# A change to a kernel

A Trainium2 kernel in Tile for eight cores. Each change is traced through the code before it is run; then its result is given, and at the end why.

## The inputs

From the reference program:

~~~python
kernel_name = 'mk_cond_resid_d4_seqx_r2_5446cb'
~~~

The reference program's inputs, by name, type and shape, before any split over the cores:

~~~text
x: bfloat16 [32, 128, 2048]
cond_128: bfloat16 [32, 128]
fside_S_0: bfloat16 [128]
L0_cond_weight: bfloat16 [128, 32, 9]
L0_cond_c_weight: bfloat16 [128, 128]
L1_cond_W0: bfloat16 [128, 128]
L1_cond_b0: bfloat16 [128]
L1_cond_W1: bfloat16 [128, 128]
L1_cond_b1: bfloat16 [128]
L1_cond_W2: bfloat16 [128, 8]
L1_cond_b2: bfloat16 [8]
L1_cond_weight: bfloat16 [8, 128, 128, 1]
L1_cond_bias_k: bfloat16 [8, 128]
L2_cond_W0: bfloat16 [128, 128]
L2_cond_b0: bfloat16 [128]
L2_cond_W1: bfloat16 [128, 128]
L2_cond_b1: bfloat16 [128]
L2_cond_W2: bfloat16 [128, 8]
L2_cond_b2: bfloat16 [8]
L2_cond_weight: bfloat16 [8, 128, 128, 1]
L2_cond_bias_k: bfloat16 [8, 128]
L3_cond_weight: bfloat16 [128, 32, 9]
L3_cond_c_weight: bfloat16 [128, 128]
~~~

## The kernel

This version passes the check below.

~~~python
from concourse import mybir
from concourse.libnrt import PhysicalAddress, logical_to_physical_core_id
import concourse.replica_groups as rg
BF = mybir.dt.bfloat16
F32 = mybir.dt.float32
ACT = mybir.ActivationFunctionType
ALU = mybir.AluOpType
AX = mybir.AxisListType
XA = 104
Z_CUTS = [0, 102, 230, 371, 512]
JOBS = [(0, Z_CUTS[k], Z_CUTS[k + 1]) for k in range(4)] + [(b, lo, hi) for b in (1, 2, 3) for lo, hi in ((0, 255), (255, 512))]
ENG = mybir.EngineType
def input_shard_spec():
    b = ("core_a", "core_b", "hbm")
    return {"x": (b, None, None), "cond_128": (b, None)}
def kernel(tc, ins, outs):
    nc = tc.nc
    out = outs[0]
    NB = 4
    with (
        tc.sbuf_pool(name="const", bufs=1) as cp,
        tc.sbuf_pool(name="work", bufs=2) as wp,
        tc.psum_pool(name="pss", bufs=3) as pss,
        tc.psum_pool(name="psm", bufs=5) as psm,
        nc.allow_non_contiguous_dma(reason="small transposed loads"),
    ):
      with tc.manual_schedule(engines={ENG.PE, ENG.DVE, ENG.Activation, ENG.Pool, ENG.SP}):
        V_, A_ = "V", "A"
        cT = cp.tile([128, NB], BF, name="cT")
        W0 = [cp.tile([128, 128], BF, name=f"W0_{l}") for l in (0, 1)]
        W1 = [cp.tile([128, 128], BF, name=f"W1_{l}") for l in (0, 1)]
        KW = [cp.tile([128, 8, 128], BF, name=f"KW_{l}") for l in (0, 1)]
        br0 = [cp.tile([1, 128], BF, name=f"br0_{l}") for l in (0, 1)]
        br1 = [cp.tile([1, 128], BF, name=f"br1_{l}") for l in (0, 1)]
        bk = [cp.tile([128, 128], BF, name=f"bk_{l}") for l in (0, 1)]
        W2 = cp.tile([128, 2, 8], BF, name="W2")
        br2 = cp.tile([1, 2, 8], BF, name="br2")
        craw = [cp.tile([128, 288], BF, name=f"craw{i}") for i in range(2)]
        cw = [cp.tile([128, 128], BF, name=f"cw{i}") for i in range(2)]
        frow = cp.tile([1, 128], BF, name="frow")
        xs = [cp.tile([128, 2048], BF, name=f"x{b}") for b in range(NB)]
        ident = cp.tile([128, 128], BF, name="ident")
        ones = cp.tile([1, 128], BF, name="ones")
        onesm = cp.tile([128, 128], BF, name="onesm")
        warm = cp.tile([128, 512], BF, name="warm")
        dummy = cp.tile([128, 8], F32, name="dummy")
        wpad = [cp.tile([128, 16, 32], BF, name=f"wpad{i}") for i in range(2)]
        S = cp.tile([128, 8, 128], BF, name="S")
        xp = [cp.tile([128, 4, 514], BF, name=f"xp{i}") for i in range(2)]
        x3 = [cp.tile([128, 4, 514], BF, name=f"x3{i}") for i in range(2)]
        yt = [cp.tile([128, 4, 512], BF, name=f"y{i}") for i in range(2)]
        eyes = cp.tile([128, 32], BF, name="eyes")
        R = cp.tile([128, 16], BF, name="R")
        own = cp.tile([128, 8], F32, name="own")
        irep = cp.tile([128, 4, 128], BF, name="irep")
        TT = [cp.tile([128, 12, 128], BF, name=f"TT{i}") for i in range(2)]
        VB = cp.tile([128, 8], F32, name="VB")
        Z = [cp.tile([128, 2048], BF, name=f"z{b}") for b in range(NB)]
        L = lambda l, n: ins[f"L{l + 1}_cond_{n}"]
        def load(eng, t, s):
            eng.dma_start(out=t, in_=s)
        nc.vector.memset(ident[:], 0.0)
        nc.vector.memset(warm[:], 0.0)
        nc.vector.memset(dummy[:], 0.0)
        nc.scalar.activation(out=dummy[:, 0:4], in_=dummy[:, 4:8], func=ACT.Gelu)
        for l in (0, 1):
            load(nc.gpsimd, br0[l][:], L(l, "b0")[:].unsqueeze(0))
        for l in (0, 1):
            load(nc.gpsimd, br1[l][:], L(l, "b1")[:].unsqueeze(0))
        for l in (0, 1):
            load(nc.gpsimd, br2[:, l, :], L(l, "b2")[:].unsqueeze(0))
        nc.vector.memset(ones[:], 1.0)
        nc.vector.memset(onesm[:], 1.0)
        for i in (0, 1):
            nc.vector.memset(wpad[i][:], 0.0)
            nc.vector.memset(bk[i][:], 0.0)
        nc.gpsimd.affine_select(out=ident[:], in_=ident[:], compare_op=ALU.not_equal, fill=1.0, base=0,
                                pattern=[[-1, 128]], channel_multiplier=1)
        load(nc.gpsimd, frow[:], ins["fside_S_0"][:].unsqueeze(0))
        for l in (0, 1):
            load(nc.gpsimd, bk[l][0:128:16, :], L(l, "bias_k")[:, :])
        load(nc.sync, cT[:], ins["cond_128"][:, :].rearrange("b d -> d b"))
        for l in (0, 1):
            load(nc.sync, W0[l][:], L(l, "W0")[:, :])
        for l in (0, 1):
            load(nc.sync, W1[l][:], L(l, "W1")[:, :])
        for l in (0, 1):
            load(nc.sync, W2[:, l, :], L(l, "W2")[:, :])
        load(nc.sync, craw[0][:], ins["L0_cond_weight"][:, :, :].rearrange("o i t -> o (i t)"))
        load(nc.sync, xs[0][:, 0:4 * XA], ins["x"][0, :, 0:4 * XA])
        for l in (0, 1):
            load(nc.sync, KW[l][:], L(l, "weight")[:, :, :, :].rearrange("k (r j) i one -> (k r) j (i one)", j=8))
        load(nc.sync, cw[0][:], ins["L0_cond_c_weight"][:, :])
        load(nc.sync, craw[1][:], ins["L3_cond_weight"][:, :, :].rearrange("o i t -> o (i t)"))
        load(nc.sync, xs[0][:, 4 * XA:2048], ins["x"][0, :, 4 * XA:2048])
        nc.vector.memset(S[:], 0.0)
        for t in xp + x3:
            nc.vector.memset(t[:, :, 0:514:513], 0.0)
        with nc.allow_low_precision("exact 0/1 sum"):
            nc.vector.reduce_sum(out=eyes[:], in_=ident[:].rearrange("p (g i) -> p i g", g=4), axis=AX.X)
        def evac(e, o, i, bias=None):
            if e == V_:
                if bias is None:
                    nc.vector.tensor_copy(out=o, in_=i)
                else:
                    nc.vector.tensor_scalar(out=o, in0=i, scalar1=bias, scalar2=None, op0=ALU.add)
            elif bias is None:
                nc.scalar.copy(out=o, in_=i)
            else:
                nc.scalar.activation(out=o, in_=i, func=ACT.Identity, bias=bias)
        def fill_a(i):
            nc.vector.tensor_copy(out=wpad[i][:, 3:12, :], in_=craw[i][:].rearrange("o (i t) -> o t i", t=9))
        def fill_b(i):
            nc.vector.tensor_tensor(out=wpad[i][:, 7, :], in0=wpad[i][:, 7, :], in1=eyes[:], op=ALU.add)
        def toeplitz_mm(i, s4):
            ps = psm.tile([128, 512], F32, name="ps_m")
            for s in range(4):
                si = 4 * s4 + s
                nc.tensor.matmul(ps[:, 128 * s:128 * s + 128], lhsT=wpad[i][:, si:si + 4, :], rhs=ident[:],
                                 start=True, stop=True)
            return ps
        def toeplitz_evac(i, s4, ps, e):
            evac(e, TT[i][:, 4 * s4:4 * s4 + 4, :], ps[:].rearrange("p (a b) -> p a b", a=4))
        cwT = [cp.tile([128, 128], BF, name=f"cwT{i}") for i in (0, 1)]
        def context_mm(i):
            ps = pss.tile([128, 512], F32, name="ps_s")
            nc.tensor.matmul(ps[:, 0:128], lhsT=cw[i][:], rhs=ident[:], start=True, stop=True)
            return ps
        def context_evac(i, ps, e):
            evac(e, cwT[i][:], ps[:, 0:128])
        def context(i):
            context_fin(i, context_acc(i))
        def context_acc(i):
            ps2 = psm.tile([128, 512], F32, name="ps_m")
            nc.tensor.matmul(ps2[:, 0:4], lhsT=cwT[i][:], rhs=cT[:], start=True, stop=False)
            nc.tensor.matmul(ps2[:, 0:4], lhsT=frow[:], rhs=ones[:, 0:4], start=False, stop=True)
            return ps2
        def context_fin(i, ps2):
            nc.vector.tensor_copy(out=VB[:, 4 * i:4 * i + 4], in_=ps2[:, 0:4])
        def groups(n):
            k = 4 if n <= 128 else 2 if n <= 256 else 1
            return [list(range(s, s + k)) for s in range(0, 4, k)]
        def conv(b, i, src, dst, m0, m1, engs, pre=None):
            n = m1 - m0
            for gi, ql in enumerate(groups(n)):
                ps = psm.tile([128, 512], F32, name="ps_m")
                for s, q in enumerate(ql):
                    for j in (-1, 0, 1):
                        for g in range(4):
                            sl = slice(32 * g, 32 * g + 32)
                            nc.tensor.matmul(ps[sl, s * n:s * n + n], lhsT=TT[i][:, 4 * j - q + 7, sl],
                                             rhs=src[:, g, 1 + m0 + j:1 + m1 + j], start=(j == -1), stop=(j == 1))
                if pre is not None:
                    pre()
                evac(engs[gi % len(engs)], dst[:, ql[0]:ql[-1] + 1, m0:m1],
                     ps[:, 0:len(ql) * n].rearrange("p (q m) -> p q m", m=n), bias=VB[:, 4 * i + b:4 * i + b + 1])
        def stage_0(b, m0, m1, engs):
            conv(b, 0, xp[b % 2], yt[b % 2], m0, m1, engs)
        def stage_3(b, m0, m1, engs, pre=None):
            conv(b, 1, x3[b % 2], Z[b][:].rearrange("c (m q) -> c q m", q=4), m0, m1, engs, pre)
        def quads(w, src, a0, a1, gs=range(4)):
            n = a1 - a0
            for gi, gl in enumerate(groups(n)):
                if gi not in gs:
                    continue
                ps = psm.tile([128, 512], F32, name="ps_m")
                for s, g in enumerate(gl):
                    for p in range(4):
                        nc.tensor.matmul(ps[32 * p:32 * p + 32, s * n:s * n + n], lhsT=w[:, 32 * g:32 * g + 32],
                                         rhs=src[:, p, a0:a1], start=True, stop=True)
                yield gl, ps
        def stage_T(b, a0, a1, engs, gs=range(4)):
            n = a1 - a0
            for gi, (gl, ps) in enumerate(quads(ident, xs[b][:].rearrange("c (m p) -> c p m", p=4), a0, a1, gs)):
                evac(engs[gi % len(engs)], xp[b % 2][:, gl[0]:gl[-1] + 1, 1 + a0:1 + a1],
                     ps[:, 0:len(gl) * n].rearrange("p (g m) -> p g m", m=n))
        def stage_M(b, a0, a1, engs):
            n = a1 - a0
            for gi, (gl, ps) in enumerate(quads(MT[b], yt[b % 2], a0, a1)):
                e = engs[gi % len(engs)]
                if e == V_ and len(gl) > 1:
                    nc.vector.tensor_tensor(
                        out=x3[b % 2][:, gl[0]:gl[-1] + 1, 1 + a0:1 + a1],
                        in0=ps[:, 0:len(gl) * n].rearrange("p (g m) -> p g m", m=n),
                        in1=U[b][:, gl[0]:gl[-1] + 1].unsqueeze(2).to_broadcast([128, len(gl), n]), op=ALU.add)
                else:
                    for s, g in enumerate(gl):
                        evac(e, x3[b % 2][:, g, 1 + a0:1 + a1], ps[:, s * n:s * n + n], bias=U[b][:, g:g + 1])
        MT = [None] * NB
        U = [None] * NB
        N1 = [None] * NB
        A2 = [None] * NB
        PU = [None] * NB
        UN = [None] * NB
        WS = [[None, None] for _ in range(NB)]
        def maps_ws(b, eng, ls):
            for l in ls:
                w = wp.tile([128, 8, 128], BF, name=f"ws{l}")
                eng.tensor_scalar(out=w[:], in0=KW[l][:], scalar1=eo[:, 4 * l + b:4 * l + b + 1], scalar2=None,
                                  op0=ALU.mult)
                WS[b][l] = w
        PA = [None] * NB
        PB = [None] * NB
        def maps_a1(b):
            PA[b] = pss.tile([128, 512], F32, name="ps_s")
            for j in range(8):
                nc.tensor.matmul(PA[b][:, 0:128], lhsT=S[:, j, :], rhs=WS[b][0][:, j, :], start=(j == 0), stop=(j == 7))
        def maps_a2(b, norm=True):
            PB[b] = pb = pss.tile([128, 512], F32, name="ps_s")
            for j in range(8):
                nc.tensor.matmul(pb[:, 0:128], lhsT=WS[b][1][:, j, :], rhs=S[:, j, :], start=(j == 0), stop=(j == 7))
            if norm:
                maps_n(b)
        def maps_n(b):
            pa = PA[b]
            N1[b] = wp.tile([128, 128], BF, name="n1")
            A2[b] = wp.tile([128, 128], BF, name="a2")
            nc.vector.scalar_tensor_tensor(out=N1[b][:], in0=pa[:, 0:128], scalar=rs[:, b:b + 1], in1=ident[:],
                                           op0=ALU.mult, op1=ALU.add)
            nc.scalar.activation(out=A2[b][:], in_=PB[b][:, 0:128], func=ACT.Copy, scale=rs[:, 4 + b:5 + b])
        def maps_compose(b):
            pm = PU[b] = pss.tile([128, 512], F32, name="ps_s")
            nc.tensor.matmul(pm[:, 0:128], lhsT=N1[b][:], rhs=A2[b][:], start=True, stop=False)
            nc.tensor.matmul(pm[:, 0:128], lhsT=N1[b][:], rhs=ident[:], start=False, stop=True)
            nc.tensor.matmul(pm[:, 128:129], lhsT=A2[b][:], rhs=abb[:, b:b + 1], start=True, stop=False)
            nc.tensor.matmul(pm[:, 128:129], lhsT=ident[:], rhs=abb[:, 4 + b:5 + b], start=False, stop=True)
            MT[b] = wp.tile([128, 128], BF, name="mt")
            UN[b] = wp.tile([128, 1], BF, name="un")
            nc.vector.tensor_copy(out=MT[b][:], in_=pm[:, 0:128])
            nc.vector.tensor_copy(out=UN[b][:], in_=pm[:, 128:129])
        def maps_u_mm(b):
            pu = PU[b]
            for g in range(4):
                nc.tensor.matmul(pu[:, 132 + g:133 + g], lhsT=irep[:, g, :], rhs=UN[b][:], start=True, stop=True)
        def maps_u_evac(b):
            pu = PU[b]
            U[b] = wp.tile([128, 4], F32, name="u")
            nc.vector.tensor_copy(out=U[b][:], in_=pu[:, 132:136])
        wps = psm.tile([128, 512], F32, name="ps_m")
        def filler(*ns):
            for n in ns:
                nc.tensor.matmul(wps[:, 0:n], lhsT=warm[:, 0:128], rhs=warm[:, 0:n], start=True, stop=True)
        filler(512, 512, 512, 512, 512)
        def mlp_layer(W, br, rhs, name, fill_n):
            ps = pss.tile([128, 512], F32, name="ps_s")
            for l in (0, 1):
                r = rhs[:, 0:4] if rhs.shape[1] == 4 else rhs[:, 4 * l:4 * l + 4]
                nc.tensor.matmul(ps[:, 4 * l:4 * l + 4], lhsT=W[l][:], rhs=r, start=True, stop=False)
                if l == 1:
                    filler(*fill_n)
                nc.tensor.matmul(ps[:, 4 * l:4 * l + 4], lhsT=br[l][:], rhs=ones[:, 0:4], start=False, stop=True)
            h = cp.tile([128, 2, 4], BF, name=name)
            nc.scalar.activation(out=h[:].rearrange("p l b -> p (l b)"), in_=ps[:, 0:8], func=ACT.Gelu)
            return h
        h1 = mlp_layer(W0, br0, cT, "h1", ())
        filler(512)
        h2 = mlp_layer(W1, br1, h1[:].rearrange("p l b -> p (l b)"), "h2", ())
        filler(512)
        nc.scalar.activation(out=dummy[:, 0:4], in_=h2[:, 0, :], func=ACT.Exp)
        hw = cp.tile([128, 2, 4, 8], BF, name="hw")
        nc.vector.tensor_tensor(out=hw[:], in0=h2[:].unsqueeze(3).to_broadcast([128, 2, 4, 8]),
                                in1=W2[:].unsqueeze(2).to_broadcast([128, 2, 4, 8]), op=ALU.mult)
        psl = pss.tile([128, 512], F32, name="ps_s")
        pl3 = psl[:, 0:64].rearrange("p (c k) -> p c k", k=8)
        nc.tensor.matmul(psl[:, 0:64], lhsT=onesm[:], rhs=hw[:].rearrange("p l b k -> p (l b k)"), start=True, stop=False)
        filler(256)
        nc.tensor.matmul(psl[:, 0:64], lhsT=ones[:], rhs=br2[:].unsqueeze(2).to_broadcast([1, 2, 4, 8]),
                         start=False, stop=True)
        fill_a(0)
        with nc.allow_low_precision("exact 0/1 sum"):
            nc.vector.reduce_sum(out=R[:], in_=ident[:].rearrange("p (k r) -> p r k", k=8), axis=AX.X)
        for j in range(8):
            nc.gpsimd.tensor_copy(out=S[:, j, :].rearrange("p (r jj) -> p r jj", jj=8)[:, :, j], in_=R[:])
        load(nc.gpsimd, cw[1][:], ins["L3_cond_c_weight"][:, :])
        fill_b(0)
        mx = cp.tile([128, 8], F32, name="mx")
        lg = cp.tile([128, 8, 8], F32, name="lg")
        ex = cp.tile([128, 8, 8], F32, name="ex")
        exo = cp.tile([128, 8, 8], F32, name="exo")
        eo = cp.tile([128, 8], F32, name="eo")
        eob = cp.tile([128, 8], BF, name="eob")
        sm = cp.tile([128, 8], F32, name="sm")
        rs = cp.tile([128, 8], F32, name="rs")
        abb = cp.tile([128, 8], BF, name="abb")
        nc.vector.reduce_max(out=mx[:], in_=pl3, axis=AX.X)
        nc.vector.tensor_tensor(out=lg[:], in0=pl3, in1=mx[:].unsqueeze(2).to_broadcast([128, 8, 8]), op=ALU.subtract)
        nc.vector.reduce_sum(out=own[:], in_=ident[:].rearrange("p (k r) -> p k r", k=8), axis=AX.X)
        nc.scalar.activation(out=ex[:], in_=lg[:], func=ACT.Exp)
        nc.vector.tensor_tensor(out=exo[:], in0=ex[:], in1=own[:].unsqueeze(1).to_broadcast([128, 8, 8]), op=ALU.mult)
        nc.vector.reduce_sum(out=sm[:], in_=ex[:], axis=AX.X)
        nc.vector.reduce_sum(out=eo[:], in_=exo[:], axis=AX.X)
        nc.vector.reciprocal(out=rs[:], in_=sm[:])
        nc.gpsimd.tensor_copy(out=eob[:], in_=eo[:])
        nc.gpsimd.tensor_copy(out=irep[:].rearrange("c g (p o) -> c g p o", p=4),
                              in_=ident[:].rearrange("c (g o) -> c g o", g=4).unsqueeze(2).to_broadcast([128, 4, 4, 32]))
        AV, VA = (A_, V_), (V_, A_)
        stage_T(0, 0, XA, (A_,))
        for s4 in range(3):
            toeplitz_evac(0, s4, toeplitz_mm(0, s4), A_)
        filler(256)
        ps_c0 = context_mm(0)
        maps_ws(0, nc.vector, (0, 1))
        context_evac(0, ps_c0, A_)
        for b in (1, 2, 3):
            load(nc.scalar, xs[b][:], ins["x"][b])
        maps_a1(0)
        ps_v0 = context_acc(0)
        fill_a(1)
        fill_b(1)
        context_fin(0, ps_v0)
        maps_a2(0, False)
        psb = pss.tile([128, 512], F32, name="ps_s")
        for l in (0, 1):
            nc.tensor.matmul(psb[:, 4 * l:4 * l + 4], lhsT=bk[l][:], rhs=eob[:, 4 * l:4 * l + 4], start=True, stop=True)
        maps_n(0)
        abn = cp.tile([128, 8], F32, name="abn")
        nc.vector.tensor_tensor(out=abn[:], in0=psb[:, 0:8], in1=rs[:], op=ALU.mult)
        stage_0(0, 0, XA - 1, (A_,))
        ps_c1 = context_mm(1)
        nc.vector.tensor_copy(out=abb[:, 0:4], in_=abn[:, 0:4])
        nc.vector.tensor_tensor(out=abb[:, 4:8], in0=abn[:, 0:4], in1=abn[:, 4:8], op=ALU.add)
        context_evac(1, ps_c1, V_)
        maps_compose(0)
        for s4 in (0, 1):
            toeplitz_evac(1, s4, toeplitz_mm(1, s4), A_)
        maps_u_mm(0)
        maps_u_evac(0)
        stage_M(0, 0, XA - 1, (V_,))
        context(1)
        stage_T(0, XA, 512, (V_, V_, A_, A_), gs=(0,))
        toeplitz_evac(1, 2, toeplitz_mm(1, 2), A_)
        stage_T(0, XA, 512, (V_, V_, A_, A_), gs=(1, 2, 3))
        stage_3(0, 0, XA - 2, (A_,))
        stage_0(0, XA - 1, Z_CUTS[2] + 1, (A_,))
        stage_T(1, 0, 512, AV, gs=(0, 1))
        stage_M(0, XA - 1, Z_CUTS[2] + 1, (V_,))
        maps_ws(1, nc.vector, (0,))
        stage_T(1, 0, 512, AV, gs=(2, 3))
        maps_a1(1)
        stage_3(0, Z_CUTS[1], Z_CUTS[2], (A_,))
        maps_ws(1, nc.vector, (1,))
        stage_0(0, Z_CUTS[2] + 1, 512, AV)
        maps_a2(1)
        stage_M(0, Z_CUTS[2] + 1, 512, VA)
        maps_compose(1)
        stage_3(0, Z_CUTS[2], Z_CUTS[3], AV)
        stage_3(0, Z_CUTS[3], 512, AV)
        for b in (1, 2, 3):
            stage_0(b, 0, 256, AV)
            if b > 1:
                maps_compose(b)
            stage_0(b, 256, 512, AV)
            maps_u_mm(b)
            maps_u_evac(b)
            stage_M(b, 0, 256, VA)
            if b < 3:
                stage_T(b + 1, 0, 512, AV, gs=(0, 1))
            stage_M(b, 256, 512, VA)
            stage_3(b, 0, 255, AV)
            if b < 3:
                maps_ws(b + 1, nc.vector, (0, 1))
                stage_T(b + 1, 0, 512, AV, gs=(2, 3))
            stage_3(b, 255, 512, AV)
            if b < 3:
                maps_a1(b + 1)
                maps_a2(b + 1)
        jobs = []
        for b, m0, m1 in JOBS:
            jobs.append((b, 4 * m0, 4 * m1))
        nj = len(jobs)
        GR = ((1,), (2, 3), (4, 5), (6, 7))
        recv = [[cp.tile([128, len(g), c1 - c0], BF, name=f"r{gi}_{j}") for j, (b, c0, c1) in enumerate(jobs)]
                for gi, g in enumerate(GR)]
        slot = lambda r, j: recv[r // 2][j][:, r - GR[r // 2][0], :]
        outr = out.rearrange("(r b) c n -> b c r n", b=NB)
        with tc.collective(replica_groups=[list(range(8))], shared_outs=[t[:] for l in recv for t in l],
                           sems=7 * nj) as cc:
            for arm in tc.SwitchCoreId([mybir.EngineType.Pool, mybir.EngineType.SP], n=128):
                r = arm.logical % 8
                tphys = logical_to_physical_core_id(arm.logical - r)
                pa = PhysicalAddress.from_phys(tphys)
                if r == 0:
                    cc.wait_entry_barrier(synchronizes=[recv[0][0][:]])
                    def store_own(j):
                        b, c0, c1 = jobs[j]
                        nc.sync.dma_start(out=out[b, :, c0:c1], in_=Z[b][:, c0:c1])
                    for j, (b, c0, c1) in enumerate(jobs):
                        store_own(j)
                        for gi, g in enumerate(GR):
                            for q in g:
                                cc.wait_inc(cc.sems[(q - 1) * nj + j], 16 if q < 4 else 8, acquire=[slot(q, j)])
                            nc.sync.dma_start(out=outr[b, :, g[0]:g[-1] + 1, c0:c1], in_=recv[gi][j][:])
                else:
                    mask = rg.get_dma_mask_from_physical(arm.pa.phys, tphys)
                    for j, (b, c0, c1) in enumerate(jobs):
                        cc.remote_dma(slot(r, j), Z[b][:, c0:c1], remote_sem=cc.sems[(r - 1) * nj + j],
                                      pid=pa.pnc, routing_id=pa.rid, dma_engine_mask=mask)
~~~

## The check

Each version is built for the chip and then run in the instruction-level simulator with its race detector on. The run must end, and the outputs must be finite and agree with the reference within bounds. A version can fail by a data race, a semaphore race, a deadlock, NaN or inf, wrong values, a read of memory that it has not written, or a refusal by the build. The simulator fills memory that was never written with NaN and refuses most reads of bytes that still belong to an earlier tile. Tile gives a tile its slot at its first write; tiles of one tag take their slots in the order in which the code first writes them, while other ready work may be reordered; a deadlock over slots is found when the kernel is built.

## Change 1, to the kernel above

~~~diff
--- before.py
+++ after.py
@@ -7,8 +7,8 @@
 ALU = mybir.AluOpType
 AX = mybir.AxisListType
 XA = 104
-Z_CUTS = [0, 102, 230, 371, 512]
-JOBS = [(0, Z_CUTS[k], Z_CUTS[k + 1]) for k in range(4)] + [(b, lo, hi) for b in (1, 2, 3) for lo, hi in ((0, 255), (255, 512))]
+Z_CUTS = [0, 102, 307, 512]
+JOBS = [(0, Z_CUTS[k], Z_CUTS[k + 1]) for k in range(3)] + [(b, lo, hi) for b in (1, 2, 3) for lo, hi in ((0, 255), (255, 512))]
 ENG = mybir.EngineType
 def input_shard_spec():
     b = ("core_a", "core_b", "hbm")
@@ -45,7 +45,7 @@
         warm = cp.tile([128, 512], BF, name="warm")
         dummy = cp.tile([128, 8], F32, name="dummy")
         wpad = [cp.tile([128, 16, 32], BF, name=f"wpad{i}") for i in range(2)]
-        S = cp.tile([128, 8, 128], BF, name="S")
+        E = cp.tile([128, 2, 4, 16], BF, name="E")
         xp = [cp.tile([128, 4, 514], BF, name=f"xp{i}") for i in range(2)]
         x3 = [cp.tile([128, 4, 514], BF, name=f"x3{i}") for i in range(2)]
         yt = [cp.tile([128, 4, 512], BF, name=f"y{i}") for i in range(2)]
@@ -92,8 +92,10 @@
             load(nc.sync, KW[l][:], L(l, "weight")[:, :, :, :].rearrange("k (r j) i one -> (k r) j (i one)", j=8))
         load(nc.sync, cw[0][:], ins["L0_cond_c_weight"][:, :])
         load(nc.sync, craw[1][:], ins["L3_cond_weight"][:, :, :].rearrange("o i t -> o (i t)"))
+        load(nc.sync, cw[1][:], ins["L3_cond_c_weight"][:, :])
         load(nc.sync, xs[0][:, 4 * XA:2048], ins["x"][0, :, 4 * XA:2048])
-        nc.vector.memset(S[:], 0.0)
+        for b in (1, 2):
+            load(nc.sync, xs[b][:], ins["x"][b])
         for t in xp + x3:
             nc.vector.memset(t[:, :, 0:514:513], 0.0)
         with nc.allow_low_precision("exact 0/1 sum"):
@@ -123,7 +125,7 @@
             evac(e, TT[i][:, 4 * s4:4 * s4 + 4, :], ps[:].rearrange("p (a b) -> p a b", a=4))
         cwT = [cp.tile([128, 128], BF, name=f"cwT{i}") for i in (0, 1)]
         def context_mm(i):
-            ps = pss.tile([128, 512], F32, name="ps_s")
+            ps = psm.tile([128, 512], F32, name="ps_m")
             nc.tensor.matmul(ps[:, 0:128], lhsT=cw[i][:], rhs=ident[:], start=True, stop=True)
             return ps
         def context_evac(i, ps, e):
@@ -176,66 +178,63 @@
                      ps[:, 0:len(gl) * n].rearrange("p (g m) -> p g m", m=n))
         def stage_M(b, a0, a1, engs):
             n = a1 - a0
-            for gi, (gl, ps) in enumerate(quads(MT[b], yt[b % 2], a0, a1)):
+            for gi, (gl, ps) in enumerate(quads(MT[:, b, :], yt[b % 2], a0, a1)):
                 e = engs[gi % len(engs)]
                 if e == V_ and len(gl) > 1:
                     nc.vector.tensor_tensor(
                         out=x3[b % 2][:, gl[0]:gl[-1] + 1, 1 + a0:1 + a1],
                         in0=ps[:, 0:len(gl) * n].rearrange("p (g m) -> p g m", m=n),
-                        in1=U[b][:, gl[0]:gl[-1] + 1].unsqueeze(2).to_broadcast([128, len(gl), n]), op=ALU.add)
+                        in1=U[:, b, gl[0]:gl[-1] + 1].unsqueeze(2).to_broadcast([128, len(gl), n]), op=ALU.add)
                 else:
                     for s, g in enumerate(gl):
-                        evac(e, x3[b % 2][:, g, 1 + a0:1 + a1], ps[:, s * n:s * n + n], bias=U[b][:, g:g + 1])
-        MT = [None] * NB
-        U = [None] * NB
-        N1 = [None] * NB
-        A2 = [None] * NB
-        PU = [None] * NB
-        UN = [None] * NB
-        WS = [[None, None] for _ in range(NB)]
-        def maps_ws(b, eng, ls):
-            for l in ls:
-                w = wp.tile([128, 8, 128], BF, name=f"ws{l}")
-                eng.tensor_scalar(out=w[:], in0=KW[l][:], scalar1=eo[:, 4 * l + b:4 * l + b + 1], scalar2=None,
-                                  op0=ALU.mult)
-                WS[b][l] = w
-        PA = [None] * NB
-        PB = [None] * NB
-        def maps_a1(b):
-            PA[b] = pss.tile([128, 512], F32, name="ps_s")
+                        evac(e, x3[b % 2][:, g, 1 + a0:1 + a1], ps[:, s * n:s * n + n], bias=U[:, b, g:g + 1])
+        N1T = cp.tile([128, 4, 128], BF, name="N1T")
+        A2T = cp.tile([128, 4, 128], BF, name="A2T")
+        N1 = cp.tile([128, 4, 128], BF, name="N1")
+        MT = cp.tile([128, 4, 128], BF, name="MT")
+        UN = cp.tile([128, 4], BF, name="UN")
+        U = cp.tile([128, 4, 4], F32, name="U")
+        PA = [None, None]
+        def maps_mix(l):
+            PA[l] = pss.tile([128, 512], F32, name="ps_s")
             for j in range(8):
-                nc.tensor.matmul(PA[b][:, 0:128], lhsT=S[:, j, :], rhs=WS[b][0][:, j, :], start=(j == 0), stop=(j == 7))
-        def maps_a2(b, norm=True):
-            PB[b] = pb = pss.tile([128, 512], F32, name="ps_s")
-            for j in range(8):
-                nc.tensor.matmul(pb[:, 0:128], lhsT=WS[b][1][:, j, :], rhs=S[:, j, :], start=(j == 0), stop=(j == 7))
-            if norm:
-                maps_n(b)
-        def maps_n(b):
-            pa = PA[b]
-            N1[b] = wp.tile([128, 128], BF, name="n1")
-            A2[b] = wp.tile([128, 128], BF, name="a2")
-            nc.vector.scalar_tensor_tensor(out=N1[b][:], in0=pa[:, 0:128], scalar=rs[:, b:b + 1], in1=ident[:],
-                                           op0=ALU.mult, op1=ALU.add)
-            nc.scalar.activation(out=A2[b][:], in_=PB[b][:, 0:128], func=ACT.Copy, scale=rs[:, 4 + b:5 + b])
-        def maps_compose(b):
-            pm = PU[b] = pss.tile([128, 512], F32, name="ps_s")
-            nc.tensor.matmul(pm[:, 0:128], lhsT=N1[b][:], rhs=A2[b][:], start=True, stop=False)
-            nc.tensor.matmul(pm[:, 0:128], lhsT=N1[b][:], rhs=ident[:], start=False, stop=True)
-            nc.tensor.matmul(pm[:, 128:129], lhsT=A2[b][:], rhs=abb[:, b:b + 1], start=True, stop=False)
-            nc.tensor.matmul(pm[:, 128:129], lhsT=ident[:], rhs=abb[:, 4 + b:5 + b], start=False, stop=True)
-            MT[b] = wp.tile([128, 128], BF, name="mt")
-            UN[b] = wp.tile([128, 1], BF, name="un")
-            nc.vector.tensor_copy(out=MT[b][:], in_=pm[:, 0:128])
-            nc.vector.tensor_copy(out=UN[b][:], in_=pm[:, 128:129])
-        def maps_u_mm(b):
-            pu = PU[b]
+                nc.tensor.matmul(PA[l][:, 64 * j:64 * j + 64], lhsT=KW[l][:, j, :],
+                                 rhs=E[:, l].rearrange("p b r -> p (b r)"), start=True, stop=True)
+        def mix(l, b):
+            return PA[l][:].rearrange("i (j b r) -> i b r j", j=8, b=4)[:, b]
+        def maps_norm(b):
+            split = lambda t: t.rearrange("i (r j) -> i r j", j=8)
+            nc.vector.scalar_tensor_tensor(out=split(N1T[:, b, :]), in0=mix(0, b), scalar=rs[:, b:b + 1],
+                                           in1=split(ident[:]), op0=ALU.mult, op1=ALU.add)
+            nc.scalar.activation(out=split(A2T[:, b, :]), in_=mix(1, b), func=ACT.Copy, scale=rs[:, 4 + b:5 + b])
+        def maps_turn(b0, b1, e):
+            pt = psm.tile([128, 512], F32, name="ps_m")
+            n = 128 * (b1 - b0)
+            for b in range(b0, b1):
+                nc.tensor.matmul(pt[:, 128 * (b - b0):128 * (b - b0) + 128], lhsT=N1T[:, b, :], rhs=ident[:],
+                                 start=True, stop=True)
+            evac(e, N1[:, b0:b1, :].rearrange("p b i -> p (b i)"), pt[:, 0:n])
+        def maps_compose(b0, b1):
+            pm = pss.tile([128, 512], F32, name="ps_s")
+            n = 128 * (b1 - b0)
+            for b in range(b0, b1):
+                c = slice(128 * (b - b0), 128 * (b - b0) + 128)
+                nc.tensor.matmul(pm[:, c], lhsT=N1[:, b, :], rhs=A2T[:, b, :], start=True, stop=False)
+                nc.tensor.matmul(pm[:, c], lhsT=N1[:, b, :], rhs=ident[:], start=False, stop=True)
+            for b in range(b0, b1):
+                c = slice(384 + b, 385 + b)
+                nc.tensor.matmul(pm[:, c], lhsT=A2T[:, b, :], rhs=abb[:, b:b + 1], start=True, stop=False)
+                nc.tensor.matmul(pm[:, c], lhsT=ident[:], rhs=abb[:, 4 + b:5 + b], start=False, stop=True)
+            nc.vector.tensor_copy(out=MT[:, b0:b1, :].rearrange("p b i -> p (b i)"), in_=pm[:, 0:n])
+            nc.vector.tensor_copy(out=UN[:, b0:b1], in_=pm[:, 384 + b0:384 + b1])
+            return pm
+        def maps_u_mm(b0, b1, pm):
             for g in range(4):
-                nc.tensor.matmul(pu[:, 132 + g:133 + g], lhsT=irep[:, g, :], rhs=UN[b][:], start=True, stop=True)
-        def maps_u_evac(b):
-            pu = PU[b]
-            U[b] = wp.tile([128, 4], F32, name="u")
-            nc.vector.tensor_copy(out=U[b][:], in_=pu[:, 132:136])
+                nc.tensor.matmul(pm[:, 400 + 4 * g + b0:400 + 4 * g + b1], lhsT=irep[:, g, :], rhs=UN[:, b0:b1],
+                                 start=True, stop=True)
+        def maps_u_evac(b0, b1, pm):
+            nc.vector.tensor_copy(out=U[:, b0:b1, :].rearrange("p b g -> p g b"),
+                                  in_=pm[:, 400:416].rearrange("p (g b) -> p g b", b=4)[:, :, b0:b1])
         wps = psm.tile([128, 512], F32, name="ps_m")
         def filler(*ns):
             for n in ns:
@@ -269,9 +268,6 @@
         fill_a(0)
         with nc.allow_low_precision("exact 0/1 sum"):
             nc.vector.reduce_sum(out=R[:], in_=ident[:].rearrange("p (k r) -> p r k", k=8), axis=AX.X)
-        for j in range(8):
-            nc.gpsimd.tensor_copy(out=S[:, j, :].rearrange("p (r jj) -> p r jj", jj=8)[:, :, j], in_=R[:])
-        load(nc.gpsimd, cw[1][:], ins["L3_cond_c_weight"][:, :])
         fill_b(0)
         mx = cp.tile([128, 8], F32, name="mx")
         lg = cp.tile([128, 8, 8], F32, name="lg")
@@ -290,6 +286,8 @@
         nc.vector.reduce_sum(out=sm[:], in_=ex[:], axis=AX.X)
         nc.vector.reduce_sum(out=eo[:], in_=exo[:], axis=AX.X)
         nc.vector.reciprocal(out=rs[:], in_=sm[:])
+        nc.vector.tensor_tensor(out=E[:].rearrange("p l b r -> p (l b) r"), in0=eo[:].unsqueeze(2).to_broadcast([128, 8, 16]),
+                                in1=R[:].unsqueeze(1).to_broadcast([128, 8, 16]), op=ALU.mult)
         nc.gpsimd.tensor_copy(out=eob[:], in_=eo[:])
         nc.gpsimd.tensor_copy(out=irep[:].rearrange("c g (p o) -> c g p o", p=4),
                               in_=ident[:].rearrange("c (g o) -> c g o", g=4).unsqueeze(2).to_broadcast([128, 4, 4, 32]))
@@ -297,73 +295,66 @@
         stage_T(0, 0, XA, (A_,))
         for s4 in range(3):
             toeplitz_evac(0, s4, toeplitz_mm(0, s4), A_)
-        filler(256)
+        maps_mix(0)
         ps_c0 = context_mm(0)
-        maps_ws(0, nc.vector, (0, 1))
+        maps_mix(1)
         context_evac(0, ps_c0, A_)
-        for b in (1, 2, 3):
-            load(nc.scalar, xs[b][:], ins["x"][b])
-        maps_a1(0)
+        maps_norm(0)
+        psb = psm.tile([128, 512], F32, name="ps_m")
+        for l in (0, 1):
+            nc.tensor.matmul(psb[:, 4 * l:4 * l + 4], lhsT=bk[l][:], rhs=eob[:, 4 * l:4 * l + 4], start=True, stop=True)
         ps_v0 = context_acc(0)
         fill_a(1)
+        maps_turn(0, 1, V_)
+        context_fin(0, ps_v0)
         fill_b(1)
-        context_fin(0, ps_v0)
-        maps_a2(0, False)
-        psb = pss.tile([128, 512], F32, name="ps_s")
-        for l in (0, 1):
-            nc.tensor.matmul(psb[:, 4 * l:4 * l + 4], lhsT=bk[l][:], rhs=eob[:, 4 * l:4 * l + 4], start=True, stop=True)
-        maps_n(0)
         abn = cp.tile([128, 8], F32, name="abn")
         nc.vector.tensor_tensor(out=abn[:], in0=psb[:, 0:8], in1=rs[:], op=ALU.mult)
         stage_0(0, 0, XA - 1, (A_,))
         ps_c1 = context_mm(1)
         nc.vector.tensor_copy(out=abb[:, 0:4], in_=abn[:, 0:4])
         nc.vector.tensor_tensor(out=abb[:, 4:8], in0=abn[:, 0:4], in1=abn[:, 4:8], op=ALU.add)
+        pm0 = maps_compose(0, 1)
+        toeplitz_evac(1, 0, toeplitz_mm(1, 0), A_)
+        t1 = toeplitz_mm(1, 1)
+        maps_u_mm(0, 1, pm0)
+        maps_u_evac(0, 1, pm0)
         context_evac(1, ps_c1, V_)
-        maps_compose(0)
-        for s4 in (0, 1):
-            toeplitz_evac(1, s4, toeplitz_mm(1, s4), A_)
-        maps_u_mm(0)
-        maps_u_evac(0)
+        toeplitz_evac(1, 1, t1, A_)
         stage_M(0, 0, XA - 1, (V_,))
         context(1)
         stage_T(0, XA, 512, (V_, V_, A_, A_), gs=(0,))
         toeplitz_evac(1, 2, toeplitz_mm(1, 2), A_)
         stage_T(0, XA, 512, (V_, V_, A_, A_), gs=(1, 2, 3))
         stage_3(0, 0, XA - 2, (A_,))
-        stage_0(0, XA - 1, Z_CUTS[2] + 1, (A_,))
+        load(nc.scalar, xs[3][:], ins["x"][3])
+        Y1 = Z_CUTS[2] + 1
+        stage_0(0, XA - 1, Y1, AV)
+        stage_0(0, Y1, 512, AV)
+        stage_M(0, XA - 1, Y1, VA)
         stage_T(1, 0, 512, AV, gs=(0, 1))
-        stage_M(0, XA - 1, Z_CUTS[2] + 1, (V_,))
-        maps_ws(1, nc.vector, (0,))
+        stage_3(0, Z_CUTS[1], Z_CUTS[2], AV)
+        for b in (1, 2, 3):
+            maps_norm(b)
+        stage_M(0, Y1, 512, VA)
+        maps_turn(1, 4, A_)
         stage_T(1, 0, 512, AV, gs=(2, 3))
-        maps_a1(1)
-        stage_3(0, Z_CUTS[1], Z_CUTS[2], (A_,))
-        maps_ws(1, nc.vector, (1,))
-        stage_0(0, Z_CUTS[2] + 1, 512, AV)
-        maps_a2(1)
-        stage_M(0, Z_CUTS[2] + 1, 512, VA)
-        maps_compose(1)
-        stage_3(0, Z_CUTS[2], Z_CUTS[3], AV)
-        stage_3(0, Z_CUTS[3], 512, AV)
+        stage_3(0, Z_CUTS[2], 512, AV)
+        pm1 = maps_compose(1, 4)
         for b in (1, 2, 3):
             stage_0(b, 0, 256, AV)
-            if b > 1:
-                maps_compose(b)
+            if b == 1:
+                maps_u_mm(1, 4, pm1)
+                maps_u_evac(1, 4, pm1)
             stage_0(b, 256, 512, AV)
-            maps_u_mm(b)
-            maps_u_evac(b)
             stage_M(b, 0, 256, VA)
             if b < 3:
                 stage_T(b + 1, 0, 512, AV, gs=(0, 1))
             stage_M(b, 256, 512, VA)
             stage_3(b, 0, 255, AV)
             if b < 3:
-                maps_ws(b + 1, nc.vector, (0, 1))
                 stage_T(b + 1, 0, 512, AV, gs=(2, 3))
             stage_3(b, 255, 512, AV)
-            if b < 3:
-                maps_a1(b + 1)
-                maps_a2(b + 1)
         jobs = []
         for b, m0, m1 in JOBS:
             jobs.append((b, 4 * m0, 4 * m1))
~~~

### Trace

**Step 1. Hunks in order.**
- `Z_CUTS` has four entries and `JOBS` takes `range(3)`, so batch 0 has 3 jobs and `nj` falls from 10 to 9.
- `S` (8×128) goes; `E` [128,2,4,16] BF comes.
- `cw[1]`, `xs[1]`, `xs[2]` load on sync; the memset of `S` goes.
- `context_mm` takes tag `ps_m` (5 slots) in place of `ps_s` (3 slots).
- `stage_M` indexes `MT[:, b, :]` and `U[:, b, ...]`.
- The `maps_*` helpers are rewritten around `PA[l]`, `N1T`, `A2T`, `N1`, `MT`, `UN`, `U`; pool `wp` loses all its tiles.
- The gpsimd build of `S` and load of `cw[1]` go; the multiply that forms `E` comes.
- The main sequence is reordered; `filler(256)` goes; `psb` moves to `ps_m`; `xs[3]` loads later on scalar.

**Step 2. Jobs and semaphores.** Jobs for b=0 are (0,102), (102,307), (307,512), as columns 0:408, 408:1228, 1228:2048. With 6 others `nj`=9 and `sems=7 * nj`=63. The index `(q - 1) * nj + j` runs 0..62, and the sender's `(r - 1) * nj + j` is the same number. Does a leftover constant 10 or 4 remain? `recv`, `slot` and both loops run over `jobs`, so no. Batch 0 still totals 2048 columns, so the receive bytes do not grow.

**Step 3. Is the mixing algebra right?** `KW` has partition p=16k+r and holds weight[k, 8r+j, i]. `R[p,r']` sums `ident` over k, so it is 1 where p mod 16 = r'. `own` selects k=p//16, so `eo[p, 4l+b]` is the exponential for that expert. `E[p,l,b,r']` is their product. `maps_mix` gives, for j=0, columns 0:64; j=3, 192:256; j=7, 448:512. Each is out[i, 16b+r] = Σ_k e·W[k,8r+j,i]. `mix(l, b)` views `i (j b r) -> i b r j`, takes b, and gives [i,r,j]. `split` orders the destination as o=8r+j. So `N1T[i,o]` is the transposed first map plus identity, and `A2T[i,o]` is the second map in the old `A2` layout. `maps_turn` computes `N1T.T @ ident` = [o,i], the old `N1` layout. The order matches.

**Step 4. Rounding.** `E` rounds each `eo` to bf16 once, where the old code rounded each product `KW*eo`. The error stays near 2^-9 relative per expert, the precision `eob` has for the bias. The multiply is not an accumulation, and the `R` sum stays inside `allow_low_precision`. A small numerical shift, not a wrong value.

**Step 5. PSUM flags in the shared banks.** In `maps_mix` eight groups are each start and stop on disjoint columns. The Trainium skill's PSUM page says that a first matmul clears bits over the bank, not data, so finished columns keep theirs. In `maps_compose(1, 4)`, b=1 writes 0:128 twice (start, then stop) before b=2 starts 128:256; b=3 uses 256:384. The bias columns are 385, 386, 387, each pair closed before the next starts. No two accumulating groups are open at once. `maps_u_mm` writes 401:404, 405:408, 409:412, 413:416, and the evacuation takes `[:, :, b0:b1]` of 400:416, exactly those. For (0,1) they are 400, 404, 408, 412. No unwritten column is read.

**Step 6. Slots of `ps_s`.** First writes: h1→0, h2→1, psl→2, `PA[0]`→0, `PA[1]`→1, `pm0`→2, `pm1`→2. Could `pm1` wait on a reader issued after it? `pm0`'s last reader is `maps_u_evac(0, 1, pm0)`, written before `maps_compose(1, 4)` on DVE. `pm0` needs psl free; its readers are `mx` and `lg`, long earlier. No cycle.

**Step 7. Slots of `ps_m`.** wps→0, stage_T→1, Toeplitz(0)→2,3,4, `ps_c0`→0, `psb`→1, `ps_v0`→2, `pt`→3, stage_0→4, `ps_c1`→0, Toeplitz(1,0)→3, `t1`→2, likely stage_M→1, context(1)→4.
- `ps_c0` needs wps done: the last remaining `filler(256)` stands earlier, beside `psl`.
- `ps_c1` needs `context_evac(0)` on ACT, whose input is already done.
- Toeplitz(1,0) stands on PE behind `maps_compose(0, 1)`, which needs `abn`. DVE order is norm, `fill_a(1)`, turn evacuation, `context_fin`, `fill_b(1)`, `abn`. The turn evacuation waits for PE's turn, which needs `N1T`, earlier on DVE. PE's stage_0 and compose do not hold `abn`.
- `t1` needs `context_fin(0)`, earlier on DVE.
- The next tile, stage_T(0) g=0, stands on PE behind context(1), which needs `context_evac(1)`. On DVE that follows `maps_u_evac(0, 1, pm0)`, whose matmuls need `UN`, copied before it.

Every wait points backward, so a build deadlock does not follow.

**Step 8. PE against ACT and DVE in the later part.** `maps_norm(1..3)` precedes `maps_turn(1, 4, A_)`; ACT evacuates `N1` before its share of `stage_T(1, ..., gs=(2, 3))`. `maps_compose(1, 4)` reads `N1[:, 1:4]`, `A2T`, `abb`, all written. `maps_u_mm(1, 4, pm1)` follows stage_0(1, 0, 256) and precedes the first `stage_M(1)`. `MT` and `U` for b=2,3 come from the same instructions, so their removed per-batch calls leave no missing writer.

**Step 9. Ranges of batch 0.** `Y1`=308. `stage_0(0, 103, 308)` reads `xp` columns 103..309; stage_T filled 1..512 and the memset 0 and 513. n=205 gives groups of two, 410 columns, within a bank. `stage_0(0, 308, 512)` has n=204, 408 columns. `stage_M` to 308 gives `x3` columns 1..308; `stage_3(0, 102, 307)` reads 102..308, just covered. `stage_3(0, 307, 512)` reads 307..513 after `stage_M(0, Y1, 512, VA)`. Together with `stage_3(0, 0, XA - 2)` the three stages write Z[0] 0..511 completely.

**Step 10. Operand rules.** `scalar_tensor_tensor` in `maps_norm` has one PSUM tensor and SBUF `ident`; the VectorE limit of one PSUM tensor input is kept. All SBUF inputs start at partition 0, so the quadrant hang has no pair. GpSimd gets no PSUM operand. `w[:, 32 * g:...]` works on the `MT[:, b, :]` access pattern as on a tile. `E[:, l].rearrange("p b r -> p (b r)")` is contiguous. Matmul outputs of 1 to 128 columns stay inside one bank.

**Step 11. Removed names, loads and space.** `S`, `WS` and `maps_ws` have no remaining use in the printed lines. `cw[1]` is loaded on sync before `context_mm(1)`; `xs[3]` is loaded before `stage_T(3)`. Pool `wp` is opened with no tile; no printed line shows an error from that. `ws0`/`ws1` freed 8 KiB and `S` 2 KiB, against four 1 KiB tiles and small ones, so space shrinks.

**Step 12. Weighing.** No fault was met. The riskiest new access is the strided read `mix(l, b)` of a bank shared by four batches, held until `maps_norm(3)`; the line `for b in (1, 2, 3): maps_norm(b)` standing before `pm1 = maps_compose(1, 4)` closes it. The remaining doubt is the empty pool and the rounding. The forecast is a pass.

Verdict before the run: it passes the check (chance of passing: 88 in 100).

### Result

The version passed the check.

## Why change 1 passed

A near version deadlocked:

~~~text
concourse.bass_interp.DeadlockException: Deadlock detected!
Tile ps_s_388 (needed by I-389, InstMatmult from kernel.py::222) is waiting for a slot of tag 'ps_s' (without tag= or offset=, a tile's tag is its name) of pool 'pss' (bufs=3); all of that tag's slots are held by ps_s_297, ps_s_308, ps_s_384.
If the tiles on a line above must be live at the same time, raise bufs= for their tag or give some of them another tag.
Core 0, ins I-390, InstMatmult from kernel.py::223 deadlocked waiting for instruction I-389, InstMatmult from kernel.py::222 to start in instruction I-390
[cut]
~~~

From that version to this one:

~~~diff
--- before.py
+++ after.py
@@ -126,5 +126,5 @@
         cwT = [cp.tile([128, 128], BF, name=f"cwT{i}") for i in (0, 1)]
         def context_mm(i):
-            ps = pss.tile([128, 512], F32, name="ps_s")
+            ps = psm.tile([128, 512], F32, name="ps_m")
             nc.tensor.matmul(ps[:, 0:128], lhsT=cw[i][:], rhs=ident[:], start=True, stop=True)
             return ps
~~~

The place most easily broken is tag `ps_s` with `bufs=3`. `PA[0]` and `PA[1]` stay live until `maps_norm(3)`, because `mix(l, b)` reads them for all four batches, so one slot is left. `pm0` must take it at `maps_compose(0, 1)`.

In the near version `context_mm` also drew from `ps_s`, so `ps_c1` took that third slot. Its reader, `context_evac(1, ps_c1, V_)`, is written on the Vector engine after `maps_u_evac(0, 1, pm0)`, which reads `pm0`. So `pm0` waited for `ps_c1`, and `ps_c1` waited, through that manually scheduled order, for `pm0`. The message shows `ps_s_388` waiting for a slot held by `ps_s_297`, `ps_s_308` and `ps_s_384`; these are `pm0`, `PA[0]`, `PA[1]` and `ps_c1`: by the diff's line numbers, lines 222 and 223 are the two matmuls of the first loop in `maps_compose`, and `ps_c1` is the last `ps_s` tile written before `pm0`. The rule comes from the message and from the slot statement in the check: a tile gets its slot at its first write, and when all slots of its tag are held that write waits until one is released.

The line that prevents it is `ps = psm.tile([128, 512], F32, name="ps_m")` in `context_mm`: `ps_c1` then uses a pool of five, and `pm0` takes the slot freed by `psl`. The kernel before the change kept `ps_c1` in `ps_s` safely because `context_evac(1, ps_c1, V_)` stood before `maps_compose(0)`, and `PA[0]` and `PB[0]` were released by `maps_n(0)`.

The trace in hindsight. Steps 6 and 7 decided it: they walk both PSUM tags and find every wait pointing backward. Step 7 places `ps_c1` in `ps_m` and notes that its evacuation follows `maps_u_evac(0, 1, pm0)`, which is the order that was fatal in the near version. The trace did not point out that the tag move of `context_mm` is what makes this harmless, and step 12 ranked the strided `mix(l, b)` read as riskiest instead. The result settles the two doubts left open, the tile-less pool `wp` and the bf16 rounding of `E`: the build accepts the first and the check's bounds admit the second. Behaviour on a chip: not run.

To carry over. When a change makes tiles of one PSUM tag live longer, count the slots left and check that the reader which frees each one is not queued behind work that needs the next tile of that tag. Here two long-lived tiles of three left room for `pm0` only because `context_mm` moved to another tag.
